# Order of the tensor engine's stages in the attention slot pass (`att_slots`): transposes of the one-hots, window sums and gathers

A Trainium2 kernel in raw Bass, reviewed for correctness before it was run.

## The reference

~~~python
import numpy as np
import jax
import jax.numpy as jnp
def _softmax(x, axis=-1):
    return jax.nn.softmax(x, axis=axis)
def _gelu(x):
    return jax.nn.gelu(x, approximate=True)
def _silu(x):
    return jax.nn.silu(x)
def _sigmoid(x):
    return jax.nn.sigmoid(x)
def _layernorm(x, axis=-1, eps=1e-05):
    m = jnp.mean(x, axis=axis, keepdims=True)
    v = jnp.var(x, axis=axis, keepdims=True)
    return (x - m) / jnp.sqrt(v + eps)
def _scatter_add(tgt, idx, src, axis=0):
    return tgt.at[idx].add(src)
def _segment_sum(src, seg, n):
    return jax.ops.segment_sum(src, seg, n)
kernel_name = 'mk_gnn_preln_d4_gnn_r8_5c631a'
def setup_inputs(seed: int=0):
    np.random.seed(seed)
    _w = jnp.asarray
    def _rec_inputs():
        import jax
        import jax.numpy as jnp
        _gk = jax.random.key(seed)
        x = -0.000202 + 1 * jax.random.normal(jax.random.fold_in(_gk, 1), (12500, 64), jnp.float32)
        src = jax.random.randint(jax.random.fold_in(_gk, 2), (200000,), 0, 12500, jnp.int32)
        dst = jax.random.randint(jax.random.fold_in(_gk, 3), (200000,), 0, 12500, jnp.int32)
        _o = jnp.argsort(dst, stable=True)
        src = src[_o]
        dst = dst[_o]
        edge_attr_64 = -8.16379e-05 + 0.999858 * jax.random.normal(jax.random.fold_in(_gk, 12), (200000, 64), jnp.float32)
        edge_weight = jax.random.uniform(jax.random.fold_in(_gk, 14), (200000,), jnp.float32, 0.0, 0.999999)
        edge_weight_n2 = jax.random.uniform(jax.random.fold_in(_gk, 15), (200000,), jnp.float32, 0.0, 0.999999)
        return (x, src, dst, edge_attr_64, edge_weight, edge_weight_n2)
    x, src, dst, edge_attr_64, edge_weight, edge_weight_n2 = _rec_inputs()
    def _L0_gnn_setup():
        import jax, jax.numpy as jnp
        import numpy as np
        N_NODES = 12500
        N_EDGES = 200000
        D = 64
        def _mlp(x, W1, b1, W2, b2):
            return jnp.dot(jax.nn.relu(jnp.dot(x, W1) + b1), W2) + b2
        key = jax.random.key(seed)
        ks = jax.random.split(key, 12)
        s = lambda fan_in: 1.0 / np.sqrt(fan_in)
        return {'node_x': jax.random.normal(ks[0], (N_NODES, D), jnp.float32), 'edge_x': jax.random.normal(ks[1], (N_EDGES, D), jnp.float32), 'sources': jax.random.randint(ks[2], (N_EDGES,), 0, N_NODES), 'targets': jax.random.randint(ks[3], (N_EDGES,), 0, N_NODES), 'msg_W1': jax.random.normal(ks[4], (3 * D, D), jnp.float32) * s(3 * D), 'msg_b1': jnp.zeros((D,), jnp.float32), 'msg_W2': jax.random.normal(ks[5], (D, D), jnp.float32) * s(D), 'msg_b2': jnp.zeros((D,), jnp.float32), 'upd_W1': jax.random.normal(ks[6], (2 * D, D), jnp.float32) * s(2 * D), 'upd_b1': jnp.zeros((D,), jnp.float32), 'upd_W2': jax.random.normal(ks[7], (D, D), jnp.float32) * s(D), 'upd_b2': jnp.zeros((D,), jnp.float32)}
    _L0_gnn_all = _L0_gnn_setup()
    _L0_gnn_in = {k: v for k, v in _L0_gnn_all.items() if k in ('msg_W1', 'msg_b1', 'msg_W2', 'msg_b2', 'upd_W1', 'upd_b1', 'upd_W2', 'upd_b2')}
    del _L0_gnn_all
    def _L1_gnn_setup():
        import jax, jax.numpy as jnp
        import numpy as np
        N, E, D_IN, D_OUT = (8192, 131072, 64, 64)
        EPS = 1e-08
        key = jax.random.key(seed)
        ks = jax.random.split(key, 8)
        h = jax.random.normal(ks[0], (N, D_IN), dtype=jnp.float32)
        edge_index = jax.random.randint(ks[1], (2, E), 0, N, dtype=jnp.int64 if jax.config.jax_enable_x64 else jnp.int32)
        adj_v = jax.random.uniform(ks[2], (E,), dtype=jnp.float32)
        deg_v = jax.random.uniform(ks[3], (E,), dtype=jnp.float32)
        W = jax.random.normal(ks[4], (D_IN, D_OUT), dtype=jnp.float32) / np.sqrt(D_IN)
        b = jax.random.normal(ks[5], (D_OUT,), dtype=jnp.float32) * 0.01
        deg_coeff = jnp.array([0.5, 0.0], dtype=jnp.float32)
        coeff_param = jnp.zeros((3,), dtype=jnp.float32)
        scale_param = 2.0 * jnp.ones((1,), dtype=jnp.float32)
        return {'h': h, 'edge_index': edge_index, 'adj_v': adj_v, 'deg_v': deg_v, 'W': W, 'b': b, 'deg_coeff': deg_coeff, 'coeff_param': coeff_param, 'scale_param': scale_param}
    _L1_gnn_all = _L1_gnn_setup()
    _L1_gnn_in = {k: v for k, v in _L1_gnn_all.items() if k in ('W', 'b', 'deg_coeff', 'coeff_param', 'scale_param')}
    del _L1_gnn_all
    def _L2_gnn_setup():
        import jax, jax.numpy as jnp
        import numpy as np
        N_NODES = 12500
        N_EDGES = 200000
        IN_DIM = 64
        HID_DIM = 64
        def _sage_conv(h, src, dst, W_l, b_l, W_r, num_nodes):
            msgs = h[src]
            agg = jax.ops.segment_sum(msgs, dst, num_segments=num_nodes)
            deg = jax.ops.segment_sum(jnp.ones((src.shape[0],), h.dtype), dst, num_segments=num_nodes)
            mean = agg / jnp.maximum(deg, 1.0)[:, None]
            return mean @ W_l + b_l + h @ W_r
        key = jax.random.key(seed)
        ks = jax.random.split(key, 8)
        s = 1.0 / np.sqrt(IN_DIM)
        return {'x': jax.random.normal(ks[0], (N_NODES, IN_DIM), dtype=jnp.float32), 'edge_index': jax.random.randint(ks[1], (2, N_EDGES), 0, N_NODES, dtype=jnp.int64), 'W1_l': jax.random.normal(ks[2], (IN_DIM, HID_DIM), dtype=jnp.float32) * s, 'b1_l': jnp.zeros((HID_DIM,), dtype=jnp.float32), 'W1_r': jax.random.normal(ks[3], (IN_DIM, HID_DIM), dtype=jnp.float32) * s, 'W2_l': jax.random.normal(ks[4], (HID_DIM, HID_DIM), dtype=jnp.float32) * s, 'b2_l': jnp.zeros((HID_DIM,), dtype=jnp.float32), 'W2_r': jax.random.normal(ks[5], (HID_DIM, HID_DIM), dtype=jnp.float32) * s}
    _L2_gnn_all = _L2_gnn_setup()
    _L2_gnn_in = {k: v for k, v in _L2_gnn_all.items() if k in ('W1_l', 'b1_l', 'W1_r', 'W2_l', 'b2_l', 'W2_r')}
    del _L2_gnn_all
    def _L3_gnn_setup():
        import jax, jax.numpy as jnp
        import numpy as np
        N_NODES = 6250
        N_EDGES = 150000
        IN_FEATS = 64
        OUT_FEATS = 64
        NEG_SLOPE = 0.01
        key = jax.random.key(seed)
        k1, k2, k3, k4, k5, k6 = jax.random.split(key, 6)
        feature = jax.random.normal(k1, (N_NODES, IN_FEATS), dtype=jnp.float32)
        attn_w = jax.random.normal(k2, (2 * IN_FEATS, 1), dtype=jnp.float32) * 0.1
        lin_w = jax.random.normal(k3, (OUT_FEATS, 2 * IN_FEATS), dtype=jnp.float32) * 0.1
        lin_b = jax.random.normal(k4, (OUT_FEATS,), dtype=jnp.float32) * 0.1
        src = jax.random.randint(k5, (N_EDGES,), 0, N_NODES, dtype=jnp.int32)
        dst = jax.random.randint(k6, (N_EDGES,), 0, N_NODES, dtype=jnp.int32)
        return {'feature': feature, 'attn_w': attn_w, 'lin_w': lin_w, 'lin_b': lin_b, 'src': src, 'dst': dst}
    _L3_gnn_all = _L3_gnn_setup()
    _L3_gnn_in = {k: v for k, v in _L3_gnn_all.items() if k in ('attn_w', 'lin_w', 'lin_b')}
    del _L3_gnn_all
    return {'x': x, 'src': src, 'dst': dst, 'edge_attr_64': edge_attr_64, 'edge_weight': edge_weight, 'edge_weight_n2': edge_weight_n2, 'L0_gnn_msg_W1': _L0_gnn_in['msg_W1'], 'L0_gnn_msg_b1': _L0_gnn_in['msg_b1'], 'L0_gnn_msg_W2': _L0_gnn_in['msg_W2'], 'L0_gnn_msg_b2': _L0_gnn_in['msg_b2'], 'L0_gnn_upd_W1': _L0_gnn_in['upd_W1'], 'L0_gnn_upd_b1': _L0_gnn_in['upd_b1'], 'L0_gnn_upd_W2': _L0_gnn_in['upd_W2'], 'L0_gnn_upd_b2': _L0_gnn_in['upd_b2'], 'L1_gnn_W': _L1_gnn_in['W'], 'L1_gnn_b': _L1_gnn_in['b'], 'L1_gnn_deg_coeff': _L1_gnn_in['deg_coeff'], 'L1_gnn_coeff_param': _L1_gnn_in['coeff_param'], 'L1_gnn_scale_param': _L1_gnn_in['scale_param'], 'L2_gnn_W1_l': _L2_gnn_in['W1_l'], 'L2_gnn_b1_l': _L2_gnn_in['b1_l'], 'L2_gnn_W1_r': _L2_gnn_in['W1_r'], 'L2_gnn_W2_l': _L2_gnn_in['W2_l'], 'L2_gnn_b2_l': _L2_gnn_in['b2_l'], 'L2_gnn_W2_r': _L2_gnn_in['W2_r'], 'L3_gnn_attn_w': _L3_gnn_in['attn_w'], 'L3_gnn_lin_w': _L3_gnn_in['lin_w'], 'L3_gnn_lin_b': _L3_gnn_in['lin_b']}
def reference(x, src, dst, edge_attr_64, edge_weight, edge_weight_n2, L0_gnn_msg_W1, L0_gnn_msg_b1, L0_gnn_msg_W2, L0_gnn_msg_b2, L0_gnn_upd_W1, L0_gnn_upd_b1, L0_gnn_upd_W2, L0_gnn_upd_b2, L1_gnn_W, L1_gnn_b, L1_gnn_deg_coeff, L1_gnn_coeff_param, L1_gnn_scale_param, L2_gnn_W1_l, L2_gnn_b1_l, L2_gnn_W1_r, L2_gnn_W2_l, L2_gnn_b2_l, L2_gnn_W2_r, L3_gnn_attn_w, L3_gnn_lin_w, L3_gnn_lin_b):
    import jax
    import jax.numpy as jnp
    def _L0_gnn_ref(node_x, edge_x, sources, targets, msg_W1, msg_b1, msg_W2, msg_b2, upd_W1, upd_b1, upd_W2, upd_b2):
        import jax, jax.numpy as jnp
        import numpy as np
        N_NODES = 12500
        N_EDGES = 200000
        D = 64
        def _mlp(x, W1, b1, W2, b2):
            return jnp.dot(jax.nn.relu(jnp.dot(x, W1) + b1), W2) + b2
        num_nodes = node_x.shape[0]
        source_x = jnp.take(node_x, sources, axis=0)
        target_x = jnp.take(node_x, targets, axis=0)
        message_in = jnp.concatenate((source_x, target_x, edge_x), axis=1)
        message_x = _mlp(message_in, msg_W1, msg_b1, msg_W2, msg_b2)
        agg = jax.ops.segment_sum(message_x, targets, num_segments=num_nodes)
        update_in = jnp.concatenate((agg, node_x), axis=1)
        return _mlp(update_in, upd_W1, upd_b1, upd_W2, upd_b2)
    def _L1_gnn_ref(h, edge_index, adj_v, deg_v, W, b, deg_coeff, coeff_param, scale_param):
        import jax, jax.numpy as jnp
        import numpy as np
        N, E, D_IN, D_OUT = (8192, 131072, 64, 64)
        EPS = 1e-08
        n_nodes = h.shape[0]
        Wh = h @ W + b
        row, col = (edge_index[0], edge_index[1])
        sc = jax.nn.softplus(deg_coeff[0] * deg_v + deg_coeff[1])
        Wr = Wh[row]
        Wc = Wh[col]
        dot = jnp.sum(Wr * Wc, axis=-1)
        nr = jnp.sqrt(jnp.sum(Wr * Wr, axis=-1))
        nc = jnp.sqrt(jnp.sum(Wc * Wc, axis=-1))
        sim = dot / jnp.maximum(nr * nc, EPS)
        sim_pos = jax.nn.relu(sim)
        sim_neg = -jax.nn.relu(-sim)
        no_diag = (row != col).astype(Wh.dtype)
        base = adj_v * sc * no_diag
        prop_pos = jax.ops.segment_sum((base * sim_pos)[:, None] * Wc, row, num_segments=n_nodes)
        prop_neg = jax.ops.segment_sum((base * sim_neg)[:, None] * Wc, row, num_segments=n_nodes)
        coeff = jax.nn.softmax(coeff_param)
        scale = jax.nn.softplus(scale_param)
        return scale * (coeff[0] * prop_pos + coeff[1] * prop_neg + coeff[2] * Wh)
    def _L2_gnn_ref(x, edge_index, W1_l, b1_l, W1_r, W2_l, b2_l, W2_r):
        import jax, jax.numpy as jnp
        import numpy as np
        N_NODES = 12500
        N_EDGES = 200000
        IN_DIM = 64
        HID_DIM = 64
        def _sage_conv(h, src, dst, W_l, b_l, W_r, num_nodes):
            msgs = h[src]
            agg = jax.ops.segment_sum(msgs, dst, num_segments=num_nodes)
            deg = jax.ops.segment_sum(jnp.ones((src.shape[0],), h.dtype), dst, num_segments=num_nodes)
            mean = agg / jnp.maximum(deg, 1.0)[:, None]
            return mean @ W_l + b_l + h @ W_r
        src, dst = (edge_index[0], edge_index[1])
        n = x.shape[0]
        h = jax.nn.relu(_sage_conv(x, src, dst, W1_l, b1_l, W1_r, n))
        out = jax.nn.relu(_sage_conv(h, src, dst, W2_l, b2_l, W2_r, n))
        return out
    def _L3_gnn_ref(feature, attn_w, lin_w, lin_b, src, dst):
        import jax, jax.numpy as jnp
        import numpy as np
        N_NODES = 6250
        N_EDGES = 150000
        IN_FEATS = 64
        OUT_FEATS = 64
        NEG_SLOPE = 0.01
        N = feature.shape[0]
        a_src, a_dst = (attn_w[:IN_FEATS, 0], attn_w[IN_FEATS:, 0])
        e = jax.nn.leaky_relu(feature[src] @ a_src + feature[dst] @ a_dst, negative_slope=NEG_SLOPE)
        emax = jax.ops.segment_max(e, dst, num_segments=N)
        emax = jnp.where(jnp.isfinite(emax), emax, 0.0)
        ex = jnp.exp(e - emax[dst])
        denom = jax.ops.segment_sum(ex, dst, num_segments=N)
        num = jax.ops.segment_sum(ex[:, None] * feature[src], dst, num_segments=N)
        hm = jnp.where(denom[:, None] > 0, num / denom[:, None], 0.0)
        h = jnp.concatenate([feature, hm], axis=1) @ lin_w.T + lin_b
        return jax.nn.relu(h)
    edge_index = jnp.stack([src, dst])
    h = jnp.maximum(_layernorm(x, axis=-1), 0.0)
    x = x + _L0_gnn_ref(h, edge_attr_64, src, dst, L0_gnn_msg_W1, L0_gnn_msg_b1, L0_gnn_msg_W2, L0_gnn_msg_b2, L0_gnn_upd_W1, L0_gnn_upd_b1, L0_gnn_upd_W2, L0_gnn_upd_b2)
    h = jnp.maximum(_layernorm(x, axis=-1), 0.0)
    x = x + _L1_gnn_ref(h, edge_index, edge_weight, edge_weight_n2, L1_gnn_W, L1_gnn_b, L1_gnn_deg_coeff, L1_gnn_coeff_param, L1_gnn_scale_param)
    h = jnp.maximum(_layernorm(x, axis=-1), 0.0)
    x = x + _L2_gnn_ref(h, edge_index, L2_gnn_W1_l, L2_gnn_b1_l, L2_gnn_W1_r, L2_gnn_W2_l, L2_gnn_b2_l, L2_gnn_W2_r)
    h = jnp.maximum(_layernorm(x, axis=-1), 0.0)
    x = x + _L3_gnn_ref(h, L3_gnn_attn_w, L3_gnn_lin_w, L3_gnn_lin_b, src, dst)
    return x
_drawn_inputs = setup_inputs
def setup_inputs(seed=0):
    import zlib
    import numpy as np
    out = dict(_drawn_inputs(seed))
    spreads = {'L0_gnn_msg_b1': (0.0, 0.1),
     'L0_gnn_msg_b2': (0.0, 0.1),
     'L0_gnn_upd_b1': (0.0, 0.336),
     'L0_gnn_upd_b2': (0.0, 0.326),
     'L1_gnn_coeff_param': (0.0, 0.1),
     'L2_gnn_b1_l': (0.0, 0.753),
     'L2_gnn_b2_l': (0.0, 0.539)}
    factors = {'edge_weight_n2': 3.747, 'L1_gnn_b': 5.423, 'L3_gnn_attn_w': 8.0, 'L3_gnn_lin_b': 3.223}
    for name, (base, spread) in spreads.items():
        noise = np.random.default_rng([zlib.crc32(name.encode()), seed]).standard_normal(out[name].shape)
        drawn = base * np.exp(spread * noise) if base else spread * noise
        out[name] = jnp.asarray(drawn.astype(out[name].dtype))
    for name, factor in factors.items():
        out[name] = (out[name] * factor).astype(out[name].dtype)
    return out
~~~

## The kernel before

This version passed the check below.

Parts that the change does not touch are left out, as marked.

~~~python
from contextlib import ExitStack
import concourse.bass as bass
from concourse import mybir
P = 128
D = 64
TPC = 8
CE = P * TPC
U = 8
LEAD = 4
HOTS = 4
KEPT = 2
KRING = 6
PE_TURNS = 4
EARLY = (2, 3)
GT = 10
XG = 42
NEG = -1.0e30
BIG = 1.0e30
TOP = 96
SB = 256
TG = 30
GE = P * TG
KF = 5
PC = 7
JP = TG // 2
ROUND = 12582912.0
SPAN = 66
# ... lines 28 to 31 left out
ALU = mybir.AluOpType
ACT = mybir.ActivationFunctionType
AX = mybir.AxisListType.X
# ... lines 35 to 39 left out
def gnn_kernel(nc, a, out):
    N, E = a["x"].shape[0], a["src"].shape[0]
    def loop(eng, start, end):
        return nc.Fori(start, end, engines=bass.OrderedEngineSet([eng.engine]), hint_back_edge=True)
    C = -(-E // CE)
    NG = -(-(N + P) // (2 * P * GT)) * 2
    NT = NG * GT
    NPAD = NT * P
    FULL, TAIL = N // P, N % P
    HALF = C // 2
    TWICE = C * CE - E
    assert C % 2 == 0 and PE_TURNS % HOTS == 0 and C * KEPT % TPC == 0 and HALF <= P and TWICE % TPC == 0 and TAIL and E >= CE and (C - 1) * CE < E
    DUP = TWICE // TPC
    NGR = -(-E // GE)
    NSB = -(-N // SB)
    TWICE_G = NGR * GE - E
    assert NGR % 2 and NSB % 2 and NSB // 2 == 24 and E >= GE
    with ExitStack() as ctx:
        def sb(name, shape, dt=F32):
            return ctx.enter_context(nc.sbuf_tensor(name, shape, dt))
        def sem(name):
            return ctx.enter_context(nc.semaphore(name))
        def dram(name, shape, dt=F32):
            return nc.dram_tensor(name, shape, dt, kind="Internal").ap()
# ... lines 64 to 67 left out
        DT = -(-C * TPC // P)
# ... lines 69 to 79 left out
        QUADS = C * KEPT // TPC
        kept_rows = dram("kept_rows", (C, P, KEPT * D))
        soft_dst = dram("soft_dst", (NPAD, 1))
        X = sb("X", [P, NT, D])
# ... lines 84 to 112 left out
        PAIRED = "src dst upd upd2 att r1 r2 l1 l2 own".split()
        PASSING, PASSING_BIAS = ("src", "dst", "upd"), ("dst", "upd", "upd2")
# ... lines 115 to 126 left out
        ps = ctx.enter_context(nc.psum_tensor("ps", [P, 8, 512], F32))
        edge_cols = ExitStack()
        dstf = edge_cols.enter_context(nc.sbuf_tensor("dstf", [P, C, TPC], F32))
        srci = edge_cols.enter_context(nc.sbuf_tensor("srci", [P, C, TPC], I32))
        w_edge = edge_cols.enter_context(nc.sbuf_tensor("w_edge", [2 * D, 2 * D], F32))
        w_upd1 = edge_cols.enter_context(nc.sbuf_tensor("w_upd1", [D, D], F32))
        w_msg2 = edge_cols.enter_context(nc.sbuf_tensor("w_msg2", [D + 1, D], F32))
        w_msg2T = edge_cols.enter_context(nc.sbuf_tensor("w_msg2T", [D, D + 1], F32))
# ... lines 135 to 238 left out
        PB, GQ = 6, GT // 2
        parts = [(b, PB * b, min(PB, GT - PB * b)) for b in range(-(-GT // PB))]
        FIRST, SECOND = 3, 5
# ... lines 242 to 271 left out
        def phase(name, take, plan, rows, early=None, counting=None):
            with ExitStack() as scratch:
                used = []
                def pair(n, shape):
                    return [scratch.enter_context(nc.sbuf_tensor(f"{name}_{n}{k}", shape, F32)) for k in range(2)]
# ... lines 277 to 591 left out
        def edge_pass(name, stages, src_table, cols, bufs, programs, rows_user, oh_user="sums", win_user="pre",
                      last_stage="acc", win_table=None, wcols=0, wroom=0, edges=False, by_row=None, pe_turns=U, oht=F32, kept=0, paces=()):
            with ExitStack() as scope:
                S = {n: scope.enter_context(nc.semaphore(f"{name}_{n}")) for n in stages.split()}
                loaded = [scope.enter_context(nc.semaphore(f"{name}_loaded{k}")) for k in range(2)]
                row_in = [scope.enter_context(nc.semaphore(f"{name}_row{k}")) for k in range(2 if by_row is not None else 0)]
                kept_in = [scope.enter_context(nc.semaphore(f"{name}_kept{h}")) for h in range(U if kept else 0)]
                FETCHED = TPC - kept
                def buf(n, shape, dt=F32, k=2):
                    return [scope.enter_context(nc.sbuf_tensor(f"{name}_{n}{i}", shape, dt)) for i in range(k)]
                B = {"G": buf("G", [P, TPC, cols], k=U), "idx": buf("idx", [P, TPC], I32, k=U),
# ... lines 603 to 622 left out
                with nc.Fori(0, rounds) as r:
# ... lines 624 to 647 left out
                    K = dict(wait_row=wait_row, S=S, B=B, at=at, rows_user=rows_user, oh_user=oh_user, wait_gather=wait_gather, wait_loads=wait_loads, chunks=chunks)
# ... lines 649 to 834 left out
        def group_setup():
            with ExitStack() as scope:
                def buf(n, shape, dt=F32):
                    return scope.enter_context(nc.sbuf_tensor("g_" + n, shape, dt))
# ... lines 839 to 842 left out
                made, cut, turned, plus, weighed = (scope.enter_context(nc.semaphore("g_" + n)) for n in ("made", "cut", "turned", "plus", "weighed"))
# ... lines 844 to 941 left out
        def build_slots(name, groups, depth, final):
            with ExitStack() as scope:
                S = {n: scope.enter_context(nc.semaphore(f"{name}_{n}")) for n in
                     "oh fields tot tots carry cnt most prod rank dlo off inside late slot ohslot routed base ids turned rows".split()}
                iota_in = scope.enter_context(nc.semaphore(f"{name}_iota_in"))
                loaded = [scope.enter_context(nc.semaphore(f"{name}_loaded{k}")) for k in range(depth)]
                left = [scope.enter_context(nc.semaphore(f"{name}_left{k}")) for k in range(depth)]
                def buf(n, shape, dt=F32, k=depth):
                    return [scope.enter_context(nc.sbuf_tensor(f"{name}_{n}{i}", shape, dt)) for i in range(k)]
# ... lines 951 to 963 left out
                NB = NSB * TG // 3
# ... lines 965 to 1199 left out
        STEPS, BATCH, RING = NSB // 2 + 1, 5, 5
        QS = -(-NGR // PC)
        W65 = D + 1
        HALVES = 4
        WIN = NGR * 2 * 3 * W65
        def att_slots():
            with ExitStack() as scope:
                S = {n: scope.enter_context(nc.semaphore(f"att_{n}")) for n in
                     "block ohT flip0 flip1 ohs0 ohs1 gathered taken prod dot guard recip sim pos neg weight v hi rest mid lo summed red added".split()}
                rows_in = [scope.enter_context(nc.semaphore(f"att_rows_in{k}")) for k in range(4)]
                win_in = [scope.enter_context(nc.semaphore(f"att_win_in{k}")) for k in range(QS)]
                cols_in = scope.enter_context(nc.semaphore("att_cols_in"))
                rounds = nc.values_load(rounds2_i[0:1, 0:1], min_val=1, max_val=NT * TG)
                rebuild = nc.values_load(rebuild_i[0:1, 0:1], min_val=1, max_val=NGR)
                def flow(eng, *stages):
                    run_steps(eng, 2 * QS, NSB // 2, QS, stages)
                def place(i, s):
                    return i * 2 + s // QS, s % QS, i * (2 * QS) + s, min(PC, NGR - PC * (s % QS))
                with nc.Fori(0, rounds) as r:
                    with ExitStack() as inner:
                        def buf(n, shape, dt=F32, k=2):
                            return [inner.enter_context(nc.sbuf_tensor(f"att_{n}{i}", shape, dt)) for i in range(k)]
                        near = acc[:, 0:WIN // 2].bitcast(BF16).rearrange("p (g h k d) -> p g h k d", g=NGR, h=2, k=3)
                        left = acc[:, WIN // 2:NPAD]
                        RW = 2 * PC * P
# ... lines 1225 to 1228 left out
                        V = [keep[:, NGR * NSB + k * PC * D:NGR * NSB + (k + 1) * PC * D].rearrange("p (c d) -> p c d", d=D) for k in range(4)]
                        ohT, ohs = buf("ohT", [P, 2, 2, PC * P], BF16), buf("ohs", [P, PC, SB], BF16, 4)
                        C_, Vp = buf("C", [P, PC, W65], F32, 4), buf("Vp", [P, PC, 3 * D], BF16, 4)
                        far, own = buf("far", [P, 2, 3, W65], BF16), buf("own", [P, 2, NGR])
                        t, weight, red = buf("t", [P, 6, 2 * PC], F32, 1)[0], buf("weight", [P, 2 * PC], F32, 2), buf("red", [P, 2, D], F32, 1)[0]
                        def sp_load(sp, i, s):
                            b, q, n, m = place(i, s)
                            need(sp, S["ohT"], n - 3)
                            hold(sp)
                            sp.dma_start(rows[s % 4][:, :, 0:m * P], pair_rows[bass.ds(b, 1), :, q * PC * P:(q * PC + m) * P].broadcast_to([P, 2, m * P])).then_inc(rows_in[s % 4], 16)
# ... lines 1239 to 1244 left out
                            need(act, S["weight"], b * (QS // 2) - QS // 2)
                            hold(act)
                            act.activation(far[k][:].rearrange("p h k d -> p h (k d)"), T[:, bass.ds(2 * b, 2), :], ACT.Copy)
                            one = bass.ds(b, 1)
                            act.activation(own[k][:, 0, :], base[:, :, one].rearrange("p g o -> p (g o)"), ACT.Copy, scale=coef[:, 10:11])
                            act.activation(own[k][:, 1, :], base[:, :, one].rearrange("p g o -> p (g o)"), ACT.Copy, scale=coef[:, 11:12]).then_inc(S["block"], 1)
                        def act_next(act, i, s):
                            b, q, n, m = place(i, s)
                            if q == QS // 2 and not (isinstance(i, int) and i * 2 + s // QS == NSB - 1):
                                act_block(act, b + 1, (s // QS + 1) % 2)
                        def act_take(act, i, s):
                            b, q, n, m = place(i, s)
                            act.wait_ge(S["gathered"], n + 1)
                            need(act, S["v"], n - 3)
                            act.activation(C_[s % 4][:, 0:m, :], ps[:, 2 + s % 2, 0:m * W65].rearrange("p (c d) -> p c d", d=W65), ACT.Copy).then_inc(S["taken"], 1)
                        def seconds(b, q):
                            return b * (QS - 1) + q
                        def turned(k, m):
                            return ps[:, 6 + k, :].bitcast(BF16)[:, 0:m * SB].rearrange("p (c n) -> p c n", n=SB)
                        def act_one_hots(act, i, s):
                            b, q, n, m = place(i, s)
                            need(act, S["summed"], n - 3)
                            act.wait_ge(S["flip0"], n + 1)
                            act.activation(ohs[s % 4][:, 0:HALVES, :], turned(0, HALVES), ACT.Copy).then_inc(S["ohs0"], 1)
                            if m > HALVES:
                                act.wait_ge(S["flip1"], seconds(b, q) + 1)
                                act.activation(ohs[s % 4][:, HALVES:m, :], turned(1, m - HALVES), ACT.Copy).then_inc(S["ohs1"], 1)
                        def act_hi(act, i, s):
                            b, q, n, m = place(i, s)
                            act.wait_ge(S["v"], n + 1)
                            need(act, S["summed"], n - 3)
                            act.activation(Vp[s % 4][:, 0:m, 0:D], V[s % 4][:, 0:m, :], ACT.Copy).then_inc(S["hi"], 1)
                        def act_mid(act, i, s):
                            b, q, n, m = place(i, s)
                            act.wait_ge(S["rest"], n + 1)
                            act.activation(Vp[s % 4][:, 0:m, D:2 * D], V[s % 4][:, 0:m, :], ACT.Copy).then_inc(S["mid"], 1)
                        def dve_v(dve, i, s):
                            b, q, n, m = place(i, s)
                            dve.wait_ge(S["weight"], pair_of(i, s) + 1)
                            need(dve, S["lo"], n - 3)
                            w = weight[s // 2 % 2][:, s % 2 * PC:s % 2 * PC + m].rearrange("p (c o) -> p c o", o=1).broadcast_to([P, m, D])
                            dve.tensor_tensor(V[s % 4][:, 0:m, :], C_[s % 4][:, 0:m, 0:D], w, ALU.mult).then_inc(S["v"], 1)
                        def dve_rest(dve, i, s):
                            b, q, n, m = place(i, s)
                            dve.wait_ge(S["hi"], n + 1)
                            v = V[s % 4][:, 0:m, :]
                            dve.tensor_tensor(v, v, Vp[s % 4][:, 0:m, 0:D], ALU.subtract).then_inc(S["rest"], 1)
                        def dve_lo(dve, i, s):
                            b, q, n, m = place(i, s)
                            dve.wait_ge(S["mid"], n + 1)
                            dve.tensor_tensor(Vp[s % 4][:, 0:m, 2 * D:3 * D], V[s % 4][:, 0:m, :], Vp[s % 4][:, 0:m, D:2 * D], ALU.subtract).then_inc(S["lo"], 1)
                        def dve_turned(dve, i, s):
                            b, q, n, m = place(i, s)
                            dve.wait_ge(rows_in[s % 4], (i * (QS // 2) + s // 4 + 1) * 16)
                            need(dve, S["gathered"], n - 1)
                            need(dve, S["flip0"], n - 1)
                            need(dve, S["flip1"], seconds(b, max(q - 1, 0)))
                            for f in range(2):
                                for half in range(2):
                                    ins = dve.tensor_scalar(ohT[s % 2][:, f, half, 0:m * P], rows[s % 4][:, f, 0:m * P], iota_p1[:, half:half + 1], None, ALU.is_equal)
                            ins.then_inc(S["ohT"], 1)
                        def pair_of(i, s):
                            return i * QS + s // 2
                        def dve_dot(dve, i, s):
                            b, q, n, m = place(i, s)
                            at = slice(s % 2 * PC, s % 2 * PC + m)
                            dve.wait_ge(S["taken"], n + 1)
                            need(dve, S["guard"], n)
                            need(dve, S["dot"], n)
                            dve.tensor_tensor(prod[:, 0:m, :], ps[:, s % 2, 0:m * W65].rearrange("p (c d) -> p c d", d=W65), C_[s % 4][:, 0:m, :], ALU.mult).then_inc(S["prod"], 1)
                            dve.wait_ge(S["prod"], n + 1)
                            need(dve, S["weight"], pair_of(i, s))
                            dve.tensor_scalar(t[:, 0, at].rearrange("p (c o) -> p c o", o=1), prod[:, 0:m, D:W65], 1.0e-8, None, ALU.max).then_inc(S["guard"], 1)
                            dve.tensor_reduce(t[:, 1, at], prod[:, 0:m, 0:D], AX, ALU.add).then_inc(S["dot"], 1)
                        def dve_weight(dve, i, s):
                            b, q, n, m = place(i, s)
                            if s % 2 == 0:
                                return
                            p, w = pair_of(i, s), PC + m
                            mine = own[s // QS][:, :, (q - 1) * PC:(q - 1) * PC + w]
                            dve.wait_ge(S["guard"], n + 1)
                            dve.reciprocal(t[:, 2, 0:w], t[:, 0, 0:w]).then_inc(S["recip"], 1)
                            dve.wait_ge(S["dot"], n + 1)
                            dve.wait_ge(S["recip"], p + 1)
                            dve.tensor_tensor(t[:, 3, 0:w], t[:, 1, 0:w], t[:, 2, 0:w], ALU.mult).then_inc(S["sim"], 1)
                            dve.wait_ge(S["sim"], p + 1)
                            dve.scalar_tensor_tensor(t[:, 4, 0:w], t[:, 3, 0:w], 0.0, mine[:, 0, :], ALU.max, ALU.mult).then_inc(S["pos"], 1)
                            dve.scalar_tensor_tensor(t[:, 5, 0:w], t[:, 3, 0:w], 0.0, mine[:, 1, :], ALU.min, ALU.mult).then_inc(S["neg"], 1)
                            dve.wait_ge(S["pos"], p + 1)
                            dve.wait_ge(S["neg"], p + 1)
                            need(dve, S["v"], n - 3)
                            dve.tensor_tensor(weight[s // 2 % 2][:, 0:w], t[:, 4, 0:w], t[:, 5, 0:w], ALU.add).then_inc(S["weight"], 1)
                        def dve_add(dve, i, s):
                            b, q, n, m = place(i, s)
                            if q != QS - 1:
                                return
                            dve.wait_ge(S["summed"], n + 1)
                            dve.tensor_reduce(red[:], ps[:, 4 + s // QS, 0:6 * D].rearrange("p (h k d) -> p h d k", h=2, d=D), AX, ALU.add).then_inc(S["red"], 1)
                            dve.wait_ge(S["red"], b + 1)
                            x = X[:, bass.ds(2 * b, 2), :]
                            dve.tensor_tensor(x, x, red[:], ALU.add)
                        def pe_gather(pe, i, s):
                            b, q, n, m = place(i, s)
                            if q == 0:
                                pe.wait_ge(S["block"], b + 1)
                            if isinstance(i, int) and i == 0 and s < QS:
                                pe.wait_ge(win_in[q], 16 * m)
                            pe.wait_ge(S["ohT"], n + 1)
                            need(pe, S["taken"], n - 1)
                            need(pe, S["prod"], n - 1)
                            for c in range(m):
                                for f, bank in ((0, 0), (1, 2)):
                                    for half in range(2):
                                        rows_of = far[s // QS] if f == 0 else near[:, q * PC + c]
                                        for k in range(3):
                                            ins = pe.matmul(ps[:, bank + s % 2, c * W65:(c + 1) * W65], ohT[s % 2][:, f, half, c * P:(c + 1) * P], rows_of[:, half, k, :],
                                                            start=(half == 0 and k == 0), stop=(half == 1 and k == 2))
                            ins.then_inc(S["gathered"], 1)
                        def pe_flip(pe, i, s):
                            b, q, n, m = place(i, s)
                            need(pe, S["ohs0"], n)
                            hold(pe)
                            for c in range(HALVES):
                                for half in range(2):
                                    ins = pe.transpose(turned(0, HALVES)[:, c, half * P:(half + 1) * P], ohT[s % 2][:, 0, half, c * P:(c + 1) * P], ident_b[:])
                            ins.then_inc(S["flip0"], 1)
                            if m > HALVES:
                                need(pe, S["ohs1"], seconds(b, q))
                                hold(pe)
                                for c in range(HALVES, m):
                                    for half in range(2):
                                        ins = pe.transpose(turned(1, m - HALVES)[:, c - HALVES, half * P:(half + 1) * P], ohT[s % 2][:, 0, half, c * P:(c + 1) * P], ident_b[:])
                                ins.then_inc(S["flip1"], 1)
                        def pe_sum(pe, i, s):
                            b, q, n, m = place(i, s)
                            pe.wait_ge(S["lo"], n + 1)
                            pe.wait_ge(S["ohs0"], n + 1)
                            need(pe, S["ohs1"], seconds(b, q) + (m > HALVES))
                            if q == 0:
                                need(pe, S["red"], b - 1)
                            for c in range(m):
                                for half in range(2):
                                    ins = pe.matmul(ps[:, 4 + s // QS, half * 3 * D:(half + 1) * 3 * D], ohs[s % 4][:, c, half * P:(half + 1) * P], Vp[s % 4][:, c, :],
                                                    start=(q == 0 and c == 0 and half == 0), stop=(q == QS - 1 and c == m - 1), skip_group_check=True)
                            ins.then_inc(S["summed"], 1)
                        with nc.Block() as block:
                            @block.sync
                            def _(sp):
                                sp.dma_start(keep[:, 0:NGR * NSB], bcol[:]).then_inc(cols_in, 16)
                                with nc.allow_non_contiguous_dma("rows for every partition"):
                                    flow(sp, (0, sp_load))
                            @block.vector
                            def _(dve):
                                flow(dve, (0, dve_turned), (3, dve_rest), (4, dve_lo), (6, dve_add), (1, dve_dot), (1, dve_weight), (2, dve_v))
                                dve.drain()
                                next_slots(dve)
                            @block.scalar
                            def _(act):
                                act.wait_ge(cols_in, 16)
                                act_block(act, 0, 0)
                                flow(act, (1, act_one_hots), (3, act_mid), (0, act_take), (0, act_next), (2, act_hi))
                            @block.tensor
                            def _(pe):
                                flow(pe, (5, pe_sum), (0, pe_gather), (0, pe_flip))
                        with nc.Block() as block:
                            @block.sync
                            def _(sp):
                                for s in [*S.values(), *rows_in, *win_in, cols_in, s_held]:
                                    sp.sem_clear(s)
                    build_slots("att_next", rebuild, 1, False)
        def slot_sums(name):
            with ExitStack() as scope:
                S = {n: scope.enter_context(nc.semaphore(f"{name}_{n}")) for n in "ohT ohd gathered taken summed red turned added coff coh csum cadd".split()}
                chunk_in = gathered[0:2]
                rows_in = [scope.enter_context(nc.semaphore(f"{name}_rows_in{k}")) for k in range(RING)]
                cols_in = [scope.enter_context(nc.semaphore(f"{name}_cols_in{k}")) for k in range(2)]
                rounds = nc.values_load(rounds3_i[0:1, 0:1], min_val=1, max_val=NT * TG)
                rebuild = nc.values_load(rebuild3_i[0:1, 0:1], min_val=1, max_val=NGR)
                def flow(eng, *stages):
                    run_steps(eng, 2 * STEPS, XG // 2, 0, stages)
                def place(i, s):
                    g, q = i * 2 + s // STEPS, s % STEPS
                    return g, q, i * (2 * STEPS) + s, min(2, NSB - 2 * q)
                with nc.Block() as block:
                    @block.vector
                    def _(dve):
                        move_bases(dve, True)
                with nc.Fori(0, rounds) as r:
                    with ExitStack() as inner:
                        def buf(n, shape, dt=F32, k=2):
                            return [inner.enter_context(nc.sbuf_tensor(f"{name}_{n}{i}", shape, dt)) for i in range(k)]
                        rows, ohT = buf("rows", [P, 2 * BATCH * P], BF16, RING), buf("ohT", [P, 2, 2 * BATCH * P], BF16)
                        cols, ohd = buf("cols", [P, NSB]), buf("ohd", [P, 2, SB], BF16, RING)
                        chunk_rows, chunk_off = buf("chunk_rows", [P, TPC, 3 * D], BF16), buf("chunk_off", [P, TPC], BF16)
                        chunk_oh = buf("chunk_oh", [P, TPC // 2, P, 2], BF16)
                        G, red = buf("G", [P, 2, 3 * D], BF16, RING), buf("red", [P, 2, D])
                        def batch(i, s):
                            n = min(2 * BATCH, NSB - 2 * (s % STEPS)) * P
                            return i * (2 * STEPS // BATCH) + s // BATCH, s // BATCH % RING, s // BATCH % 2, n
                        def sp_load(sp, i, s):
                            g, q, n, m = place(i, s)
                            if q == 0:
                                need(sp, S["ohd"], n - STEPS)
                                hold(sp)
                                sp.dma_start(cols[s // STEPS][:], dcol[bass.ds(g, 1)].rearrange("o p n -> p (o n)")).then_inc(cols_in[s // STEPS], 16)
                            if q % BATCH == 0:
                                nb, ring, b, w = batch(i, s)
                                need(sp, S["ohT"], nb - RING + 1)
                                hold(sp)
                                sp.dma_start(rows[ring][:, 0:w], srow[bass.ds(g, 1), 2 * q * P:2 * q * P + w].broadcast_to([P, w])).then_inc(rows_in[ring], 16)
                        def dve_one_hots(dve, i, s):
                            g, q, n, m = place(i, s)
                            if q % BATCH == 0:
                                nb, ring, b, w = batch(i, s)
                                dve.wait_ge(rows_in[ring], (g + 1) * 16)
                                need(dve, S["gathered"], n - BATCH)
                                for half in range(2):
                                    ins = dve.tensor_scalar(ohT[b][:, half, 0:w], rows[ring][:, 0:w], iota_p1[:, half:half + 1], None, ALU.is_equal)
                                ins.then_inc(S["ohT"], 1)
                            if q == 0:
                                dve.wait_ge(cols_in[s // STEPS], (i + 1) * 16)
                            need(dve, S["summed"], n - RING + 1)
                            for c in range(m):
                                ins = dve.tensor_scalar(ohd[s % RING][:, c, :], iota256[:], cols[s // STEPS][:, 2 * q + c:2 * q + c + 1], None, ALU.is_equal)
                            ins.then_inc(S["ohd"], 1)
                        def dve_reduce(dve, i, s):
                            g, q, n, m = place(i, s)
                            if q != STEPS - 1:
                                return
                            need(dve, S["turned"], g - 1)
                            dve.wait_ge(S["summed"], n + 1)
                            view = ps[:, 5 + s // STEPS, 0:6 * D].rearrange("p (h k d) -> p h d k", h=2, d=D)
                            dve.tensor_reduce(red[s // STEPS][:], view, AX, ALU.add).then_inc(S["red"], 1)
                        def dve_add(dve, i, s):
                            g, q, n, m = place(i, s)
                            if q != STEPS - 1:
                                return
                            first = dve.value_load(gbase_i[0:1, bass.ds(g, 1)], min_val=0, max_val=N)
                            dve.wait_ge(S["turned"], g + 1)
                            need(dve, S["added"], g)
                            dve.wait_ge(S["cadd"], g + 1)
                            w = acc[0:D, bass.ds(first, SB)]
                            dve.tensor_tensor(w, w, ps[0:D, 7, 0:SB], ALU.add).then_inc(S["added"], 1)
                        def pool_chunks(pool):
                            for n in range(XG):
                                need(pool, S["csum"], n - 1)
                                for j in range(TPC):
                                    pool.indirect_dma_start(chunk_rows[n % 2][:, j, :], None, sage_rows, bass.IndirectOffsetOnAxis(
                                        ap=chunk_src[:, n, j:j + 1], axis=0)).then_inc(chunk_in[n % 2], 16)
                        def dve_chunk(dve, i, s):
                            n, k = i * 2 + s // STEPS, s // STEPS
                            if s % STEPS:
                                return
                            need(dve, S["coh"], n - 1)
                            dve.tensor_scalar(chunk_off[k][:], chunk_dst[:, bass.ds(n, 1), :].rearrange("p o j -> p (o j)"), base_bc[:, bass.ds(n + (C - XG), 1)], None, ALU.subtract).then_inc(S["coff"], 1)
                            need(dve, S["csum"], n - 1)
                            dve.wait_ge(S["coff"], n + 1)
                            pairs = chunk_off[k][:].rearrange("p (a o t) -> p a o t", o=1, t=2).broadcast_to([P, TPC // 2, P, 2])
                            dve.tensor_tensor(chunk_oh[k][:], chunk_iota[:], pairs, ALU.is_equal).then_inc(S["coh"], 1)
                        def dve_chunk_add(dve, i, s):
                            n = i * 2 + s // STEPS
                            if s % STEPS:
                                return
                            first = dve.value_load(base_i[0:1, bass.ds(n + (C - XG), 1)], min_val=0, max_val=N)
                            dve.wait_ge(S["csum"], n + 1)
                            need(dve, S["added"], n)
                            need(dve, S["cadd"], n)
                            w = acc[0:D, bass.ds(first, P)]
                            dve.tensor_tensor(w, w, ps[0:D, 7, SB:SB + P], ALU.add).then_inc(S["cadd"], 1)
                        def pe_chunk(pe, i, s):
                            n, k, j = i * 2 + s // STEPS, s // STEPS, s % STEPS
                            if j >= TPC:
                                return
                            if j == 0:
                                need(pe, S["added"], n)
                                need(pe, S["cadd"], n)
                                pe.wait_ge(S["coh"], n + 1)
                                pe.wait_ge(chunk_in[k], (i + 1) * (16 * TPC))
                            for part in range(3):
                                ins = pe.matmul(ps[0:D, 7, SB:SB + P], chunk_rows[k][:, j, part * D:(part + 1) * D], chunk_oh[k][:, j // 2, :, j % 2],
                                                start=(j == 0 and part == 0), stop=(j == TPC - 1 and part == 2))
                            if j == TPC - 1:
                                ins.then_inc(S["csum"], 1)
                        def act_take(act, i, s):
# ... lines 1529 to 1531 left out
                            act.activation(G[s % RING][:, 0:m, :], ps[:, s % RING, 0:m * 3 * D].rearrange("p (c n) -> p c n", c=m), ACT.Copy).then_inc(S["taken"], 1)
                        def pe_gather(pe, i, s):
                            g, q, n, m = place(i, s)
                            nb, ring, b, w = batch(i, s)
                            if q % BATCH == 0:
                                pe.wait_ge(S["ohT"], nb + 1)
                            need(pe, S["taken"], n - RING + 1)
                            for c in range(m):
                                at = (q % BATCH * 2 + c) * P
                                for half in range(2):
                                    ins = pe.matmul(ps[:, s % RING, c * 3 * D:(c + 1) * 3 * D], ohT[b][:, half, at:at + P], T[:, 2 * (2 * q + c) + half, 0:3 * D],
                                                    start=(half == 0), stop=(half == 1))
                            ins.then_inc(S["gathered"], 1)
                        def pe_sum(pe, i, s):
                            g, q, n, m = place(i, s)
                            pe.wait_ge(S["taken"], n + 1)
# ... lines 1548 to 1566 left out
                        with nc.Block() as block:
                            @block.sync
                            def _(sp):
                                with nc.allow_non_contiguous_dma("rows for every partition"):
                                    flow(sp, (0, sp_load))
                            @block.vector
                            def _(dve):
                                flow(dve, (0, dve_one_hots), (18, dve_chunk), (11, dve_reduce), (21, dve_add), (33, dve_chunk_add))
                                dve.drain()
                                next_slots(dve, 12)
                                move_bases(dve, False)
                            @block.scalar
                            def _(act):
                                flow(act, (0, act_take))
                            @block.gpsimd
                            def _(pool):
                                pool_chunks(pool)
                            @block.tensor
                            def _(pe):
                                flow(pe, (0, pe_gather), (2, pe_sum), (16, pe_turn), (23, pe_chunk))
                        with nc.Block() as block:
                            @block.gpsimd
# ... lines 1589 to 1718 left out
        count_s = counts.enter_context(nc.sbuf_tensor("count_s", [P, JP, NSB, 2], BF16))
        count_slot = counts.enter_context(nc.sbuf_tensor("count_slot", [P, JP, P, 2], BF16))
# ... lines 1721 to 1731 left out
        rows_made = turned_rows.enter_context(nc.sbuf_tensor("rows_made", [P, DT, P], I16))
# ... lines 1733 to 1849 left out
        T = tables.enter_context(nc.sbuf_tensor("T", [P, NT, 3 * (D + 1)], BF16))
# ... lines 1851 to 1856 left out
        chunk_src = chunks_kept.enter_context(nc.sbuf_tensor("chunk_src", [P, XG, TPC], I32))
        chunk_dst = chunks_kept.enter_context(nc.sbuf_tensor("chunk_dst", [P, XG, TPC], F32))
        chunk_iota = chunks_kept.enter_context(nc.sbuf_tensor("chunk_iota", [P, TPC // 2, P, 2], BF16))
# ... lines 1860 to 1888 left out
        dstf = edge_cols.enter_context(nc.sbuf_tensor("dstf_again", [P, C, TPC], F32))
        srci = edge_cols.enter_context(nc.sbuf_tensor("srci_again", [P, C, TPC], I32))
# ... lines 1891 to 1918 left out
def kernel(**inputs):
# ... lines 1920 to 1925 left out
    for name, v in inputs.items():
        v = _np.ascontiguousarray(v)
        arrays[name] = v
        aps[name] = nc.dram_tensor(name, v.shape, _mybir.dt.from_np(v.dtype), kind="ExternalInput").ap()
    out = nc.dram_tensor("result", inputs["x"].shape, F32, kind="ExternalOutput").ap()
# ... lines 1931 to 1934 left out
~~~

## The change

In each step of the slot pass, the tensor engine now turns the one-hots first, then sums an older step, then gathers. The transposes read the one-hots in `ohT`; issuing them first is meant to let the scalar engine copy the turned one-hots out of PSUM while the sums and gathers run. `pe_flip` used to get its wait on `ohT` through `pe_gather`. Since it now comes first, it takes that wait itself.

~~~diff
--- before.py
+++ after.py
@@ -1361,8 +1361,9 @@
                                                             start=(half == 0 and k == 0), stop=(half == 1 and k == 2))
                             ins.then_inc(S["gathered"], 1)
                         def pe_flip(pe, i, s):
                             b, q, n, m = place(i, s)
+                            pe.wait_ge(S["ohT"], n + 1)
                             need(pe, S["ohs0"], n)
                             hold(pe)
                             for c in range(HALVES):
                                 for half in range(2):
@@ -1404,9 +1405,9 @@
                                 act_block(act, 0, 0)
                                 flow(act, (1, act_one_hots), (3, act_mid), (0, act_take), (0, act_next), (2, act_hi))
                             @block.tensor
                             def _(pe):
-                                flow(pe, (5, pe_sum), (0, pe_gather), (0, pe_flip))
+                                flow(pe, (0, pe_flip), (5, pe_sum), (0, pe_gather))
                         with nc.Block() as block:
                             @block.sync
                             def _(sp):
                                 for s in [*S.values(), *rows_in, *win_in, cols_in, s_held]:
~~~

## The check

The check is the build for the chip, then a run in the instruction-level simulator with its race detector on. The run must end, and the outputs must be finite and agree with the reference within bounds. The ways it can end:

A. it passes
B. a data race: two accesses to the same memory (SBUF, PSUM or DRAM) that nothing orders, a PSUM bank conflict among them
C. a semaphore race: a wait that different increments can meet, or an increment or clear that is not ordered with a wait and can change what the wait sees
D. deadlock or hang: instructions wait on each other for ever, whether the build finds the cycle, the simulator stops, or the run times out
E. NaN or inf turns up in an output or on the way
F. wrong values: finite, but they differ from the reference by more than the check allows
G. a read of memory that was never written or still holds another tile's data, or an access out of bounds
H. the build refuses the kernel: no space, an operand or instruction that the hardware rules do not allow, or a check of the builder such as low-precision accumulation
I. the chip stops the program with an error

## The review, before the run

The bodies of `run_steps`, `need` and `hold` are not shown. Their uses fit three readings. A stage `(lag, fn)` runs `fn` on step t − lag, stages run in the listed order, and `need` is a `wait_ge` that does nothing for values of zero or less.

**Sizes.** NGR = 53, PC = 7 and QS = 8, so m is 7 for q = 0..6 and 4 for q = 7. There are 49 blocks and 392 steps. `flip1` and `ohs1` occur seven times per block, which matches `seconds(b, q)`.

**`ohT`, two buffers.** DVE writes `ohT[s % 2]`; the gathers and transposes read it. The new `pe.wait_ge(S["ohT"], n + 1)` covers the read that now comes first. For reuse, `dve_turned` waits for `gathered` and `flip0` at n − 1 and for `flip1` at `seconds(b, max(q - 1, 0))`. These cover step n − 2 whichever of gather and flip is issued first. Safe.

**PSUM banks.** Transposes write banks 6 and 7, gathers banks 0 to 3, sums banks 4 and 5. Bank 6 is guarded by `need(pe, S["ohs0"], n)` and bank 7 by `need(pe, S["ohs1"], seconds(b, q))`. Transposes share no bank with an open accumulation group, so the order change cannot disturb a sum. Safe.

**Operands and numerics.** Shapes, dtypes, `start`/`stop` flags and indices are unchanged. Each semaphore gets the same number of increments, from the same engine. Nothing new can be read unwritten, leave its bounds or change a value.

**Wait cycles.** This is the place that deserves the least trust, because PE is in order and one of its stages has moved ahead of another.

- PE step t is now `pe_flip(t)`, `pe_sum(t-5)`, `pe_gather(t)`.
- `pe_flip(t)` waits for `ohs0` ≥ t, so ACT must have finished `act_one_hots(t-1)`.
- `act_one_hots(n)` writes `ohs[s % 4]`, a ring of four. It starts with `need(act, S["summed"], n - 3)`. For n = t − 1 that is `summed` ≥ t − 4, so `pe_sum` must have finished steps 0 to t − 5.
- `pe_sum(t-5)` gives that last increment. It now sits behind `pe_flip(t)` in PE's own stream.

With numbers, steps 0 to 4 run, since `pe_sum` has no work and `n - 3` is at most zero for the one-hots of steps 0 to 3. At PE step 5, `pe_flip(5)` finds `ohT` at 6, because DVE needs only `gathered` ≥ 4, `flip0` ≥ 4 and `flip1` ≥ 4 from PE for that. It then waits for `ohs0` ≥ 5.

ACT at its step 5 opens with `act_one_hots(4)`. `flip0` is already 5, but the stage needs `summed` ≥ 1. The only source of that is `pe_sum(0)`, the next stage on PE, which cannot issue until `pe_flip(5)` has passed. ACT stands at `summed`, PE at `ohs0`, and DVE soon stops for want of `taken` and `gathered`. No other engine increments either semaphore.

The old order had no such cycle, though no slack either. `pe_sum(t-5)` came before `pe_flip(t)`. Its inputs, `lo(t-5)` from DVE step t − 1 and `ohs0` ≥ t − 4, did not depend on PE step t. Making the transposes first would need a fifth `ohs` buffer with `n - 4` in the wait, or a sum lag of 4 with its inputs ready in time.

**What could undo this.** `run_steps` could sort stages by lag, but the DVE list (0, 3, 4, 6, 1, 1, 2) looks hand-ordered, so listed order is very likely kept. `need` could be looser than a plain wait, but `need(dve, S["gathered"], n - 1)` on a two-deep ring is exact only with plain semantics.

**Race before the hang.** In steps 0 to 4 every access keeps its ordering, so no race should be reported first.

Chances: A 3%, B 1%, C 1%, D 93%, E 0%, F 1%, G 0%, H 1%, I 0%.

Forecast: D.

## The result

The version deadlocked.

~~~text
DeadlockException: Deadlock detected!
simulate(): machine quiescent with 7 timeline(s) still parked — deadlock:
  core 0 I-10154: parked on SemWait { wait: SyncWait { sync_type: semaphore, id: 249, ant_name: Some("att_summed"), wait_mode: sem_ge_imm, wait_value: Some(1), wait_reg: None }, receive_overhead_ns: 4 }
  core 0 I-11302: parked on SemWait { wait: SyncWait { sync_type: semaphore, id: 232, ant_name: Some("att_ohs0"), wait_mode: sem_ge_imm, wait_value: Some(5), wait_reg: None }, receive_overhead_ns: 12 }
  core 0 I-15573: parked on SemWait { wait: SyncWait { sync_type: semaphore, id: 96, ant_name: Some("barrier_Pool_Activation_PE_DVE_SP_gather"), wait_mode: sem_ge_imm, wait_value: Some(4), wait_reg: None }, receive_overhead_ns: 8 }
  core 0 I-8569: parked on SemWait { wait: SyncWait { sync_type: semaphore, id: 229, ant_name: Some("att_ohT"), wait_mode: sem_ge_imm, wait_value: Some(8), wait_reg: None }, receive_overhead_ns: 0 }
  core 0 I-8892: parked on SemWait { wait: SyncWait { sync_type: semaphore, id: 245, ant_name: Some("att_hi"), wait_mode: sem_ge_imm, wait_value: Some(4), wait_reg: None }, receive_overhead_ns: 7 }
  core 0 I-8894: parked on DeviceAcquire { device: Engine { engine: DVE, component: WAIT_STAGE }, role: OTHER, parts: DeviceParts { mask: 65535, mode: 0 } }
  core 0 I-8897: parked on DeviceAcquire { device: Engine { engine: DVE, component: WAIT_STAGE }, role: OTHER, parts: DeviceParts { mask: 65535, mode: 0 } }
  Core 0: ACT waits for PE, PE waits for ACT.
  The program has branches, so an instruction said to be still to come may never run.
  Core 0: ACT is stuck at I-10154 (EventSemaphore, just before kernel.py:1268): att_summed (Sem249) is 0 and must be >= 1. PE I-11335 (Matmult, kernel.py:1388) would add 1, but comes 30 instructions after I-11302, where PE is stuck; 39 more instructions would add to it.
  Core 0: PE is stuck at I-11302 (EventSemaphore, just before kernel.py:1370): att_ohs0 (Sem232) is 4 and must be >= 5. ACT I-10115 (Activation, kernel.py:1268) adds 1 on each pass of its loop, and ACT is stuck in that loop at I-10154; 39 more instructions would add to it.
  Core 0: DVE is stuck at I-8892 (TensorTensor, kernel.py:1291): att_hi (Sem245) is 3 and must be >= 4. ACT I-10127 (Activation, kernel.py:1276) adds 1 on each pass of its loop, and ACT is stuck in that loop at I-10154; 39 more instructions would add to it.
[cut]
~~~

## The repair

A later version passed the same check. Against the failing version:

~~~diff
--- before.py
+++ after.py
@@ -1400,19 +1400,19 @@
                                 dve.drain()
                                 next_slots(dve)
                             @block.scalar
                             def _(act):
                                 act.wait_ge(cols_in, 16)
                                 act_block(act, 0, 0)
                                 flow(act, (1, act_one_hots), (3, act_mid), (0, act_take), (0, act_next), (2, act_hi))
                             @block.tensor
                             def _(pe):
-                                flow(pe, (0, pe_flip), (5, pe_sum), (0, pe_gather))
+                                flow(pe, (5, pe_sum), (0, pe_flip), (0, pe_gather))
                         with nc.Block() as block:
                             @block.sync
                             def _(sp):
                                 for s in [*S.values(), *rows_in, *win_in, cols_in, s_held]:
                                     sp.sem_clear(s)
                     build_slots("att_next", rebuild, 1, False)
         def slot_sums(name):
             with ExitStack() as scope:
                 S = {n: scope.enter_context(nc.semaphore(f"{name}_{n}")) for n in "ohT ohd gathered taken summed red turned added coff coh csum cadd".split()}
~~~

## Why

The cause is the new list `flow(pe, (0, pe_flip), (5, pe_sum), (0, pe_gather))`. In step t the tensor engine now issues `pe_flip(t)`, then `pe_sum(t-5)`, then `pe_gather(t)`. The scalar engine's step t begins with `act_one_hots(t-1)`.

Two existing waits close a cycle across that order.

- `need(pe, S["ohs0"], n)` in `pe_flip` guards PSUM bank 6. For step t it needs `act_one_hots(t-1)` to have copied the turned one-hots out.
- `need(act, S["summed"], n - 3)` in `act_one_hots` guards the four buffers `ohs[s % 4]`. For n = t − 1 it needs `summed` ≥ t − 4, so `pe_sum(t-5)` must be done.

Count the steps. In steps 0 to 4 `pe_sum` has no work, and the one-hots of steps 0 to 3 ask for `summed` ≥ 0 or less. So `ohs0` reaches 4 and `summed` stays 0.

In step 5 the code order on PE is `pe_flip(5)` first and `pe_sum(0)` second. On ACT, `act_one_hots(4)` comes first.

- PE stops in `pe_flip(5)`: `att_ohs0` is 4 and must be 5. The holder, `act_one_hots(4)`, is where ACT stands.
- ACT stops in `act_one_hots(4)`: `att_summed` is 0 and must be 1. The holder is the last matmul of `pe_sum(0)`, which lies behind `pe_flip(5)` in PE's own stream.

The message gives these values, says that "ACT waits for PE, PE waits for ACT", and puts the missing increment "30 instructions after I-11302". Those 30 take in the 14 transposes of `pe_flip(5)` and the 14 matmuls of `pe_sum(0)`, the last of which is I-11335.

The other stops follow. DVE reaches its step 6, where `dve_turned(6)` brings `ohT` to 7 and `dve_rest(3)` needs `hi` ≥ 4. `act_hi(3)` belongs to ACT step 5, behind the stuck `act_one_hots(4)`, so `att_hi` stays 3. The wait for `att_ohT` ≥ 8 fits `need(sp, S["ohT"], n - 3)` in `sp_load` at n = 11.

The repair is one line: `flow(pe, (5, pe_sum), (0, pe_flip), (0, pe_gather))`. `pe_sum(0)` now precedes `pe_flip(5)`. Its inputs do not depend on PE step 5: `lo(0)` comes from DVE step 4, `mid(0)` and `rest(0)` from step 3, `hi(0)` from step 2. So `summed` reaches 1, `act_one_hots(4)` runs, `ohs0` reaches 5 and the transposes go on. The same holds at every t, since `pe_sum(t-5)` waits, besides `red` of two blocks earlier, only for `lo`, `ohs0` and `ohs1` of steps up to t − 5.

This cures the fault. No wait value, buffer or increment changed; only the order that closed the cycle did. The transposes still precede the gathers, as in the failing version.

The other changed line, `pe.wait_ge(S["ohT"], n + 1)` in `pe_flip`, plays no part in the deadlock, since `ohT` had already reached 7. The repair keeps it, because `pe_flip` still reads `ohT` before `pe_gather` takes its own wait.

The bodies of `run_steps`, `need` and `hold` are left out, and the message is cut. The engine of I-8569 and of the barrier I-15573 is not named. None of this changes the cycle, which the tool states outright.

## On a chip

It would very likely hang on a chip too (not run): the engines meet only through semaphores, and the Trainium skill's "Debugging Trainium Hangs" lists an unsatisfiable set of semaphore waits as a cause of kernel hangs. By the skill's "TensorE: Matmul & The Clock Gate", only weight loads are pulled ahead and matmuls stay in program order, so `pe_sum` could not overtake the stuck `pe_flip`.

## The review in hindsight

The review was right. The deciding step was to put a number on the ring: `act_one_hots(n)` "starts with `need(act, S["summed"], n - 3)`. For n = t − 1 that is `summed` ≥ t − 4", and then to note that this increment "now sits behind `pe_flip(t)` in PE's own stream". The predicted stops, `ohs0` ≥ 5 on PE and `summed` ≥ 1 on ACT, are the ones the tool printed.

One side remark does not hold and one is incomplete. "DVE soon stops for want of `taken` and `gathered`" names the wrong wait. In DVE step 6 `dve_rest(3)` is listed before `dve_dot`, and it waits for `hi` ≥ 4, which `act_hi(3)` cannot give.

The suggested "fifth `ohs` buffer" would also need an index other than `s`. `s` runs over 2 * QS = 16 positions and 16 is not a multiple of 5, so with `s % 5` the steps at s = 15 and the next s = 0 would share a buffer. The review also did not name the smaller cure, sum first and then transposes before gathers.

## What to carry to other kernels

When stages of one in-order engine are reordered, list for each stage moved forward what it waits for, and follow that wait through the other engines back to this engine. If the chain ends in a stage of the same step that now comes later, the engines deadlock.

A ring's depth decides how far the chain reaches: here four `ohs` buffers and a sum lag of 5 left `pe_sum(t-5)` needed before `pe_flip(t)`. Count to the first step where the `n - 3` wait turns positive, because here the earlier steps ran cleanly. Adding the data wait that the moved stage used to inherit is necessary, but says nothing about such cycles.
